# A change to a kernel

A Trainium2 kernel in raw Bass for eight cores. Each change is traced through the code before it is run; then its result is given, and at the end why.

## The inputs

The reference program's inputs, by name, type and shape, before any split over the cores:

~~~text
L0_attn_x: float32 [4, 4096, 1024]
L0_attn_qW: float32 [4, 256, 256]
L0_attn_qb: float32 [4, 256]
L0_attn_kW: float32 [4, 256, 256]
L0_attn_kb: float32 [4, 256]
L0_attn_vW: float32 [4, 256, 256]
L0_attn_vb: float32 [4, 256]
L0_attn_oW: float32 [4, 256, 256]
L0_attn_ob: float32 [4, 256]
L0_attn_J: float32 [1024]
L0_ffn_weight: float32 [1024, 1024]
L0_ffn_bias: float32 [1024]
L1_attn_Wq: float32 [1024, 1024]
L1_attn_bq: float32 [1024]
L1_attn_Wk: float32 [1024, 128]
L1_attn_bk: float32 [128]
L1_attn_Wv: float32 [1024, 128]
L1_attn_bv: float32 [128]
L1_attn_Wo: float32 [1024, 1024]
L1_attn_bo: float32 [1024]
L1_ffn_W_r: float32 [1024, 1024]
L1_ffn_W_k: float32 [1024, 1024]
L1_ffn_W_v: float32 [1024, 1024]
L1_ffn_mu_r: float32 [1024]
L1_ffn_mu_k: float32 [1024]
~~~

## The kernel

This version passes the check below. Parts that the changes do not touch are left out, as marked.

~~~python
import numpy as np
import ml_dtypes
import contextlib
import concourse.bass as bass
import concourse.mybir as mybir
from concourse.bass_utils import run_bass_kernel_spmd
F32 = mybir.dt.float32
BF16 = mybir.dt.bfloat16
F32R = mybir.dt.float32r
I32 = mybir.dt.int32
AF = mybir.ActivationFunctionType
ALU = mybir.AluOpType
AX = mybir.AxisListType
MAGIC = float(np.float32(1.5 * 2 ** 23))
D = 1024
SEQ = 4096
SPAN = 2176
NSL = SPAN // 128
# ... lines 19 to 26 left out
TILES = [(2048, 128), (0, 512), (512, 512), (1024, 512), (1536, 512)]
NT = len(TILES)
STEPS = [(T, c, hh, s) for T, (a, w) in enumerate(TILES) for c in range(8) for hh in (0, 1)
         for s in range(16 * w // 512)]
NST = len(STEPS)
SPP = [32 * w // 512 for a, w in TILES]
BASE = [sum(8 * SPP[t] for t in range(T)) for T in range(NT + 1)]
# ... lines 34 to 38 left out
def q_tile(i):
    return (i + 1) % NT
# ... lines 41 to 46 left out
def b_plan():
    plan = {e: {} for e in ("pe", "dve", "act", "pool", "sp")}
    def put(e, it, *what):
        plan[e].setdefault(it, []).append(what)
    def phase(T, p):
        return BASE[T] + 16 * p
    def half(at, name, T, j, nh):
        ic = 0
# ... lines 55 to 60 left out
        for nh in range(2):
# ... lines 62 to 71 left out
        for nh in range(2):
# ... lines 73 to 84 left out
    for nh in range(2):
# ... lines 86 to 94 left out
    for R in range(2, NT):
        T = R - 1
        for j in range(4):
            first(T, R, j, 2 * j)
            quantised(T, j, phase(R, 2 * j + 5) + 6, phase(R, 2 * j + 6) + 6)
            at = phase(R, 10 + 2 * j)
# ... lines 101 to 107 stand in the diff
    L = NT - 1
    B = BASE[L]
# ... lines 110 to 116 stand in the diff
    put("pool", E + 1, "wk")
    put("pool", E + 24, "w1o")
    put("pool", E + 75, "wr")
    def prep(i, at):
        for n, e in enumerate(at):
            put("pe", e, "pre", *i, n)
            put("dve" if n == 1 else "act", e + 0.5, "prev", *i, n)
    def last(j, o, z1, n1, q, z2, n2):
# ... lines 125 to 127 left out
        for nh in range(2):
# ... lines 129 to 139 left out
        for nh in range(2):
# ... lines 141 to 144 left out
        put("sp", n2, "y2", L, j)
    last(0, E + 5, E + 8.6, E + 15.2, E + 24.2, E + 42.4, E + 54)
    last(1, E + 9, E + 12.2, E + 19.2, E + 33.8, E + 55, E + 66.6)
# ... lines 148 to 161 stand in the diff
        for it in sorted(plan[e]):
            seq.setdefault(int(it) if it < whole[e] else it, []).extend(plan[e][it])
        plan[e] = seq
# ... lines 165 to 167 left out
           "r": (23.47, 22.27), "sga": (23.03, 23.46), "k": (24.52, 25.33),
           "relu": (23.46, 24.72), "sq": (27.60, 27.92), "v": (26.12, 27.78),
           "u": (28.07, 28.91)}
# ... lines 171 to 176 stand in the diff
          "pool": ("resl", "res", "r3", "mix", "sq", "z4", "r4"), "sp": ("tp", "at", "xt", "st")}
def c_plan():
    plan = {}
    for e, names in ENGINE.items():
        seq = []
        for t in range(NSL):
            for name in names:
                if name in PAIR_AT:
                    seq += [(8 * t + p + PAIR_AT[name], name, t, p) for p in range(8)]
                elif name in HALF_AT:
# ... lines 187 to 192 stand in the diff
    def __init__(self, nc, stack, known):
        self.nc, self.stack, self.known = nc, stack, known
        self.handles, self.n, self.value = {}, {}, {}
    def handle(self, sem):
        if sem not in self.handles:
            self.handles[sem] = self.stack.enter_context(self.nc.semaphore("S_" + sem))
            self.n[sem] = 0
        return self.handles[sem]
    def up(self, sem, *key, by=1):
        h = self.handle(sem)
        self.n[sem] += by
        self.value[(sem,) + key] = self.n[sem]
        return h, by
    def at(self, sem, *key):
        if self.known and (sem,) + key not in self.known:
            raise KeyError((sem,) + key)
        return self.handle(sem), self.known.get((sem,) + key, 1)
def build_program(known):
    nc = bass.Bass("TRN2", target_bir_lowering=False, dynamic_dma_scratch_size=8192)
    def din(name, shape, dt=F32):
        return nc.dram_tensor(name, shape, dt, kind="ExternalInput").ap()
# ... lines 214 to 227 left out
    MUR = din("MUR", [128, 8]); MUK = din("MUK", [128, 8])
    BANDM = din("BANDM", [128, 384], BF16)
# ... lines 230 to 235 left out
    Y2SP = nc.dram_tensor("Y2SP", [SPAN, D], BF16, kind="Internal").ap()
    YOUT = nc.dram_tensor("YOUT", [SPAN, D], F32, kind="ExternalOutput").ap()
    stack = contextlib.ExitStack()
    with (
        nc.sbuf_tensor("TY2", [128, 20000], F32) as TY2t,
        nc.sbuf_tensor("TY3", [128, 19456], F32) as TY3t,
        nc.sbuf_tensor("TE", [128, 20480], BF16) as TEt,
        nc.sbuf_tensor("TX", [128, 5120], F32) as TXt,
        nc.sbuf_tensor("BIASB", [128, 64], F32) as BIASB_t,
        nc.sbuf_tensor("SMALL", [128, 192], F32) as SMALL_t,
        nc.sbuf_tensor("IDB", [128, 128], BF16) as IDB_t,
        nc.psum_tensor("PALL", [128, 4096], F32) as PALL_t,
        stack,
        nc.Block() as block,
    ):
        C = Counts(nc, stack, known)
        up, at = C.up, C.at
        TY2 = TY2t.ap(); TY3 = TY3t.ap(); TE = TEt.ap(); TX = TXt.ap()
        BIASB = BIASB_t.ap(); SMALL = SMALL_t.ap(); PALL = PALL_t.ap(); IDB = IDB_t.ap()
        def bview(t, byte_off, cols):
            return t.bitcast(BF16)[:, byte_off // 2:byte_off // 2 + cols]
        def fview(t, byte_off, cols):
            return t.bitcast(F32)[:, byte_off // 4:byte_off // 4 + cols]
        def PB(b, a, n, dt=None):
            if dt is not None:
                return PALL.bitcast(dt)[:, 1024 * b + a: 1024 * b + a + n]
            return PALL[:, 512 * b + a: 512 * b + a + n]
# ... lines 263 to 295 left out
        WB = bview(TE, 0, 8 * D)
        def EXPS(m):
            return bview(TE, 16384, RING * 1024)[:, (m % RING) * 1024:(m % RING + 1) * 1024]
# ... lines 299 to 305 stand in the diff
        FBB = TX[:, 4096:5120]
        def ATT(T, c):
# ... lines 308 to 315 left out
        def DEN1(T, c):
            return fview(TY2, 77952 + (0 if T else c % 4 * 512), TILES[T][1])
        def XDQ(T, j):
            return bview(TE, 36864, 1024) if T == "w" and j % 2 else XD
# ... lines 320 to 326 stand in the diff
            return "tmm" if T == NT - 1 else "tdm"
        def PBANK(T, nh):
            return 4 + nh if T == NT - 1 else 7 - nh
# ... lines 330 to 332 left out
        def WFF(T):
            return WB if T < NT - 1 else FWB
        W1QB = bview(TY3, 0, 8 * D)
        W1KB = bview(TY3, 16384, D)
# ... lines 337 to 344 stand in the diff
            return TY3.bitcast(BF16)[p0:p0 + np_, 28672 + a:28672 + a + n]
        def V1(kc, n=1):
            return bview(TE, 32768 + kc * 256, n * 128)
        def Q1(c, a, n, p0=0, np_=128):
            return TY2.bitcast(BF16)[p0:p0 + np_, c * SPAN + a:c * SPAN + a + n]
# ... lines 350 to 352 left out
        WVB = bview(TY3, 0, 8 * D)
# ... lines 354 to 364 left out
        B1BB, EX, RL, DF, MF = (fview(TX, 4096 * k, D) for k in range(5))
# ... lines 366 to 369 left out
        BAND = bview(TY3, 72192, 384)
        def EDGES(hh):
            return bview(TY3, 72192 + 128 * hh, 512).rearrange("p (x c) -> p x c", c=256)[64 * hh:64 * hh + 64, :, 0:64]
        MU = fview(TY3, 72960, 16)
# ... lines 374 to 376 left out
            return SMALL[:, 32 + (t % 2) * 16 + a:32 + (t % 2) * 16 + a + n]
        UNITS = a_units()
# ... lines 379 to 395 stand in the diff
            if j:
                return (T, j - 1)
            return (T - 1, TILES[T - 1][1] // 128 - 1) if T else ("w", 7)
        @block.sync
        def _(y):
            y.dma_start(out=SMALL[:, 0:8], in_=JV).then_inc(*up("jload", by=16))
            y.dma_start(out=SMALL[:, 8:16], in_=KB4).then_inc(*up("kb4", by=16))
            y.dma_start(out=SMALL[:, 48:56], in_=KB4S).then_inc(*up("kb4s", by=16))
            y.dma_start(out=SMALL[:, 16:24], in_=QB4).then_inc(*up("qb4", by=16))
            y.wait_ge(*at("x0", 0))
            y.dma_start(out=VBST, in_=VBI.broadcast_to([128, D])).then_inc(*up("vbst", by=16))
            y.dma_start(out=OBST, in_=OBI.broadcast_to([128, D])).then_inc(*up("obst", by=16))
# ... lines 408 to 419 left out
            def q_load(g):
                T, c, hh = HEADS[g]
                a, w = TILES[T]
                for p in (0, 64):
                    y.dma_start(out=QB(g, w, p, 64), in_=QD[c, 64 * hh:64 * hh + 64, a:a + w]
                                ).then_inc(*up("ql%d" % (g % 4), g, by=16))
            y.wait_ge(*at("qst0", NT - 1))
            y.wait_ge(*at("qst1", NT - 1))
            for g in range(4):
                q_load(g)
            for dst, src_ap in ((BIASB[:, 32:40], B1Q), (BIASB[:, 40:41], B1K)):
                y.dma_start(out=dst, in_=src_ap).then_inc(*up("b1", by=16))
            y.wait_ge(*at("obd"))
            y.wait_ge(*at("aev", UIDX[("k", 7, 1)], 3))
# ... lines 434 to 439 stand in the diff
                        if k[0] >= 4:
                            y.wait_ge(*at("quant", "w", k[0] - 4))
                        y.dma_start(out=Z(k[0]), in_=FW[128 * k[0]:128 * k[0] + 128, :]
                                    ).then_inc(*up("zl%d" % (k[0] % 4), "w", k[0], by=16))
                    elif name == "t":
                        T, j = k
                        y.wait_ge(*at("quant", T, j))
                        if T == "w":
                            dst = WB.rearrange("p (c o) -> p c o", o=D)[:, :, 128 * j:128 * j + 128]
                        else:
                            dst = XDT(T, j).rearrange("p (c o) -> p c o", o=128)
# ... lines 451 to 454 left out
                        y.dma_start_transpose(dst, XDQ(T, j)).then_inc(*up("tdmw%d" % (j % 2) if T == "w" else "tdm", T, j, by=16))
                    elif name == "y2":
# ... lines 457 to 471 stand in the diff
                    T, c, hh = heads[n]
                    row = SUMD[16 * T + 2 * c + hh, 0:TILES[T][1]].unsqueeze(0)
                    y.wait_ge(*at("den", T, c, hh))
                    y.dma_start(out=row, in_=DEN1(T, c)[64 * hh:64 * hh + 1, :]
                                ).then_inc(*up("rowst%d" % hh, T, c, by=16))
                beside(n)
                if n - 2 in heads:
# ... lines 479 to 481 left out
                    y.dma_start(out=DEN1(T, c)[64 * hh:64 * hh + 64, :], in_=row.broadcast_to([64, TILES[T][1]])
                                ).then_inc(*up("spread%d" % (2 * (c % 2) + hh), T, c, by=16))
# ... lines 484 to 487 left out
                if s == HSP[T] - 1 and g + 4 < len(HEADS):
                    y.wait_ge(*at("sc", n))
                    q_load(g + 4)
# ... lines 491 to 502 stand in the diff
                    if 8 * t + p >= 9:
                        y.wait_ge(*at("pvm", (8 * t + p - 9) // 8, 0))
                        y.wait_ge(*at("pvm", (8 * t + p - 9) // 8, 1))
                    y.dma_start_transpose(PT(t, p).rearrange("p (x q) -> p x q", q=128), PX(t, p)
                                          ).then_inc(*up("ptl%d" % (p % 4), t, p, by=16))
                    continue
                if name == "at":
# ... lines 510 to 514 left out
                    y.dma_start_transpose(AT1.rearrange("p (c n) -> p c n", n=128), ATM1).then_inc(*up("ate", t, by=16))
# ... lines 516 to 528 left out
        def _(g):
            def table(dst, W_ap, sem):
                g.dma_start(out=dst, in_=W_ap).then_inc(*up(sem, by=16))
            def x_load(i):
                dst = bview(TE, 16384, 4096) if i % 2 == 0 else bview(TY3, 65536, 4096)
# ... lines 534 to 563 left out
            def weight(dst, W_ap, sem):
                g.dma_start(out=dst.rearrange("p (c n) -> p c n", c=8), in_=W_ap.rearrange("(c p) n -> p c n", p=128)
                            ).then_inc(*up(sem, by=16))
            def beside(it):
                for name, *k in BP["pool"].get(it, ()):
# ... lines 569 to 587 left out
                    elif name == "fwst":
                        g.wait_ge(*at("tdmw1", "w", 7))
                        g.wait_ge(*at("tdmw0", "w", 6))
                        g.dma_start(out=FWD, in_=WB).then_inc(*up("fwst", by=16))
                    elif name == "wld":
# ... lines 593 to 595 left out
                        if which == "o":
                            cols = slice(512 * nh[0], 512 * nh[0] + 512)
                            g.wait_ge(*at("wost"))
                            if T:
                                g.wait_ge(*at("fmm", T - 1, TILES[T - 1][1] // 128 - 1, nh[0]))
                            g.dma_start(out=WB.rearrange("p (c n) -> p c n", n=D)[:, :, cols], in_=wide[1][:, :, cols]
                                        ).then_inc(*up("wld%d" % nh[0], T, which, by=16))
# ... lines 603 to 614 stand in the diff
                        r0 = TILES[T][0] + 128 * j
                        g.dma_start(out=ZC(T, j), in_=XST[r0:r0 + 128, :]
                                    ).then_inc(*up("zx%d" % (j if T else 3), T, j, by=16))
                    elif name == "w1qkv":
                        g.wait_ge(*at("sc", BASE[4] + 2 * SPP[4] - 1))
                        weight(W1QB, W1Q, "w1q")
                        g.wait_ge(*at("sc", BASE[4] + 3 * SPP[4] - 1))
                        weight(W1KB, W1K, "w1k")
                        weight(W1VB, W1V, "w1v")
                        g.dma_start(out=B1VB, in_=B1V.broadcast_to([128, 128])).then_inc(*up("b1v", by=16))
                    elif name == "w1o":
                        g.wait_ge(*at("omm", NT - 1, 3, 1))
                        weight(W1OB, W1O, "w1o")
                    elif name == "wk":
                        g.wait_ge(*at("pv", NST - 1))
                        g.wait_ge(*at("xb", NT - 1, 3))
                        weight(WKB, WKT, "wk")
                    else:
                        g.wait_ge(*at("fmm", NT - 1, 3, 1))
# ... lines 634 to 649 stand in the diff
                    g.wait_ge(*at("resl%d" % (t % 2), t))
                    g.tensor_tensor(Z3(t), Z3(t), B1BB, ALU.add).then_inc(*up("res", t))
                elif name == "mix":
                    new, old = X3T(t)[:, :, 16:144], X3T(t)[:, :, 15:143]
                    d3, m3 = (f.rearrange("p (c x) -> p c x", x=128) for f in (DF, MF))
                    g.wait_ge(*at("xte%d" % (t % 2), t))
# ... lines 656 to 663 stand in the diff
                    for i, (dst, name_) in enumerate(((XR, "rmm"), (XK, "kmm"))):
                        if i:
                            g.wait_ge(*at("mix", t, 0))
# ... lines 667 to 672 left out
                        g.tensor_tensor(dst.rearrange("p (c x) -> p c x", x=128), m3, old, ALU.add
                                        ).then_inc(*up("mix", t, i))
                elif name in ("r3", "r4"):
                    col = 141 if name == "r3" else 157
# ... lines 677 to 694 left out
        def _(s):
            s.wait_ge(*at("jred"))
            s.activation(SMALL[:, 32:40], SMALL[:, 24:32], AF.Sin, accum_out=SMALL[:, 40:41]).then_inc(*up("sin"))
            for u, (kind, i, h) in enumerate(UNITS):
# ... lines 699 to 701 left out
                col = 0 if kind == "q" else 8 if i < 4 else 42
                for j in range(4):
                    oc = h + 2 * j
                    s.wait_ge(*at("amm", u, j))
                    if j == 0:
                        s.wait_ge(*at("bias"))
# ... lines 708 to 710 left out
                    s.activation(SQ(h, j, n), PB(4 * (u % 2) + j, 0, n), AF.Square,
                                 bias=BIASB[:, col + oc:col + oc + 1]).then_inc(*up("sq", u, j))
                s.wait_ge(*at("ssum", u))
# ... lines 714 to 719 stand in the diff
                        s.wait_ge(*at("tmm", T, j))
# ... lines 721 to 746 stand in the diff
                beside(m)
                s.wait_ge(*at("sc", m))
                if m >= RING:
                    s.wait_ge(*at("pv", (m - RING) | 1))
                s.activation(EXPS(m), PB(2 * (m % 3), 0, 1024), AF.Exp, scale=0.125).then_inc(*up("exp", m))
# ... lines 752 to 760 stand in the diff
                        c = 2 * p + hh
                        if hh == 0 and 8 * t + p >= 4:
                            s.wait_ge(*at("ptl%d" % (p % 4), t if p > 3 else t - 1, (p - 4) % 8))
                        op = s.activation(PX(t, p)[:, hh * 384:hh * 384 + 384], PB(2 * (p % 2) + hh, 0, 384), AF.Exp,
                                          bias=NEGM(t, c, 1), scale=1.0, accum_out=DEN(t, 8 * hh + p, 1))
                    op.then_inc(*up("ex", t, p))
# ... lines 767 to 790 left out
        def _(v):
# ... lines 792 to 834 left out
            for u, (kind, i, h) in enumerate(UNITS):
# ... lines 836 to 876 left out
                col = 0 if kind == "q" else 8 if i < 4 else 42
# ... lines 878 to 891 left out
                for j in range(4):
                    oc = h + 2 * j
                    dst = KB(oc, 512 * i, n) if kind == "k" else QS(h, j, n)
# ... lines 895 to 931 left out
            def add_half(name, T, j, nh, mm, base_ready):
# ... lines 933 to 935 left out
                v.tensor_tensor(zh, PB(PBANK(T, nh), 0, 512), zh, ALU.add).then_inc(*up(name, T, j, nh))
            def stats(name, T, j, base, done):
                for nh in range(2):
                    v.wait_ge(*at(name, T, j, nh))
# ... lines 940 to 945 stand in the diff
                        quant(T, j, 0 if name == "qa" else 1)
                    elif name == "z1":
                        add_half("z1", T, j, k[0], "omm", ("xb", T, j))
# ... lines 949 to 955 left out
                    elif name == "z2":
                        add_half("z2", T, j, k[0], "fmm", ("xf", T, j))
# ... lines 958 to 977 stand in the diff
                            v.wait_ge(*at("y2sp", *prev_chunk(T, j)))
                        v.tensor_scalar(Y2O(T, j), ZC(T, j), SMALL[:, 172:173], SMALL[:, 173:174], ALU.subtract, ALU.mult
                                        ).then_inc(*up("n2", T, j))
            def head_out(T, c, hh):
# ... lines 982 to 984 left out
                v.wait_ge(*at("pv", HEND(T, c, hh)))
                v.tensor_scalar(DEN1(T, c)[lo:lo + 1, :], PB(6 + hh, 0, w)[64:65, :], SHIFT[64:65, :], None, ALU.mult
                                ).then_inc(*up("den", T, c, hh))
                v.tensor_scalar(NUM1(T, c)[lo:lo + 64, :], PB(6 + hh, 0, w)[0:64, :], SHIFT[0:64, :], None, ALU.mult
                                ).then_inc(*up("hd", T, c, hh))
            def pair_out(T, c):
# ... lines 991 to 999 left out
                elif old >= 0:
                    v.wait_ge(*at("omm", old // 8 + 1, 3, 1))
# ... lines 1002 to 1009 left out
                    pair_out(*pairs[n])
                beside(n)
# ... lines 1012 to 1021 stand in the diff
                    if t >= 2 and p == 0:
                        v.wait_ge(*at("ex", t - 2, 7))
                    v.tensor_reduce(NEGM(t, 2 * p, 2), s_, AX.X, ALU.max, negate=True).then_inc(*up("mx", t, p))
                elif name == "na":
                    nh, = k
                    if nh == NA_FIRST:
                        v.wait_ge(*at("ex", t, 7))
# ... lines 1029 to 1078 left out
        def _(t):
# ... lines 1080 to 1082 left out
            for u, (kind, i, h) in enumerate(UNITS):
# ... lines 1084 to 1096 left out
                for j in range(4):
                    if u >= 2:
                        t.wait_ge(*at("aev", u - 2, j))
                    dst = PB(4 * (u % 2) + j, 0, n)
# ... lines 1101 to 1110 left out
            bank = {4: ("exp", NST - 3), 5: ("exp", NST - 3), 6: ("aev", NU - 1, 3), 7: ("aev", NU - 1, 3)}
            def free(b):
                if bank[b]:
                    t.wait_ge(*at(*bank[b]))
# ... lines 1115 to 1129 left out
            def pv(m):
# ... lines 1131 to 1144 left out
                op.then_inc(*up("pv", m + 1))
                if last:
                    bank[6 + hh] = ("hd", T, c, hh)
            def product(name, T, j, nh, ics, lhs, weight, done):
# ... lines 1149 to 1151 left out
                for ic in range(*ics):
                    op = t.matmul(PB(b, 0, 512), lhs(ic), weight[:, ic * D + nh * 512:ic * D + nh * 512 + 512],
                                  start=(ic == 0), stop=(ic == 7))
# ... lines 1155 to 1160 stand in the diff
                        nh, *ics = part
                        if ics[0] == 0:
                            t.wait_ge(*at("wld%d" % nh, T, "o"))
# ... lines 1164 to 1167 left out
                    elif name == "t":
                        t.wait_ge(*at("quant", T, j))
                        t.wait_ge(*at("idb"))
                        free(4)
                        for c in range(8):
# ... lines 1173 to 1209 stand in the diff
                            t.wait_ge(*at("wld%d" % nh, T, "f"))
                            t.wait_ge(*at(TEV(T), T, j))
                        product("fmm", T, j, nh, ics, lambda ic: XDT(T, j)[:, 128 * ic:128 * ic + 128], WFF(T), "z2")
            t.wait_ge(*at("aev", NU - 2, 3))
            for n in range(NST + 8):
# ... lines 1215 to 1218 left out
                if n % 2 and 5 <= n < NST + 4:
                    pv(n - 5)
                beside(n)
# ... lines 1222 to 1232 stand in the diff
                free(b_)
                for ic in range(8):
                    op = t.matmul(PB(b_, 0, 512), lhs[:, 128 * ic:128 * ic + 128],
                                  weight[:, ic * D + nh * 512:ic * D + nh * 512 + 512], start=(ic == 0), stop=(ic == 7))
# ... lines 1237 to 1244 stand in the diff
                    if whole:
                        for hh in (0, 1):
                            t.matmul(PB(2 * p + hh, 0, 384), IDB, BAND, start=True, stop=False, skip_group_check=True)
# ... lines 1248 to 1262 left out
                elif name == "pv":
                    nh, = k
                    b_ = DENSE[(name, t_, nh)]
# ... lines 1266 to 1284 left out
                elif name == "k":
                    nh, = k
                    t.wait_ge(*at("mix", t_, 1))
                    t.wait_ge(*at("wk"))
                    b_ = DENSE[(name, t_, nh)]
# ... lines 1290 to 1294 left out
                    op.then_inc(*up("kmm", t_, nh))
                    bank[b_] = ("relu", t_, nh)
                else:
# ... lines 1298 to 1304 stand in the diff
def build():
    return build_program(build_program({})[1])[0]
def make_inputs(core, inp):
# ... lines 1308 to 1318 left out
    band = np.where((j >= i) & (j <= i + 255), 0.0, -1e30).astype(np.float32)
# ... lines 1320 to 1368 left out
~~~

## The check

Each version is built for the chip and then run in the instruction-level simulator with its race detector on. The run must end, and the outputs must be finite and agree with the reference within bounds. A version can fail by a data race, a semaphore race, a deadlock, NaN or inf, wrong values, a read of memory that it has not written, or a refusal by the build. The simulator fills memory that was never written with NaN and refuses most reads of bytes that still belong to an earlier tile.

## Change 1, to the kernel above

~~~diff
--- before.py
+++ after.py
@@ -101,7 +101,7 @@
             end = R == NT - 1 and j == 3
             second(T, R, j, 8 + 2 * j, phase(R, 9 + 2 * j) + 18.5, *((at + 3, at + 5, at + 6) if end else
                                                                       (at + 6, at + 9, at + 12)))
-            put("pool", at + (7 if end else 16), "xld", R, j)
+            put("pool", phase(R, 14) + 4 if end else at + 16, "xld", R, j)
         for nh in range(2):
             put("pool", phase(R, 6 + nh) + 19, "wld", T, "f", nh)
             put("pool", phase(R, 14 + nh) + 19, "wld", R, "o", nh)
@@ -110,7 +110,7 @@
     put("pool", B + 100, "w1qkv")
     put("sp", phase(L, 13) + 9, "x2", 4)
     put("sp", phase(L, 14) + 13, "x2", 0)
-    put("sp", phase(L, 15) + 9, "x2", 1)
+    put("sp", NST + 7.5, "x2", 1)
     E = NST + 8
     put("pool", E, "wld", L, "f")
     put("sp", E + 1, "x2", 2)
@@ -148,14 +148,10 @@
     last(2, E + 14, E + 16.2, E + 23.2, E + 45.4, E + 67.6, E + 70.6)
     last(3, E + 18, E + 20.2, E + 32.8, E + 58, E + 71.6, E + 76)
     prep((4, -1), [E + 0.5 * n for n in range(10)])
-    prep((0, -1), [E + e for e in (13.5, 17.5, 21.7, 23.5, 25.3, 27, 28.8, 30.6, 32.4, 38)])
-    prep((1, -1), [E + 40 + 2.1 * n for n in range(10)])
-    prep((2, -1), [E + 62.1 + 1.8 * n for n in range(10)])
-    for j in range(4):
-        e = E + 80 + 5 * j
-        put("pe", e, "yt", L, j)
-        put("act", e + 0.4, "yte", L, j)
-        prep((3, j), [e + 0.5 + 0.45 * n for n in range(10)])
+    prep((0, -1), [E + e for e in (4.6, 4.65, 4.7, 4.75, 4.8, 13.5, 17.5, 21.7, 23.5, 25.3)])
+    prep((1, -1), [E + e for e in (27, 28.8, 30.6, 32.4, 38, 40, 41.5, 43, 48, 49.5)])
+    put("sp", E + 50, "band")
+    put("sp", E + 55, "b1o")
     whole = {"pe": NST + 8, "dve": NST + 13, "act": NST, "pool": 0, "sp": NST + 8}
     for e in plan:
         seq = {}
@@ -171,6 +167,9 @@
 CHUNK_AT = {"resl": 4.14, "res": 8.97, "at": 10.43, "st3": 15.85, "r3": 17.52, "n3": 16.99,
             "xt": 17.96, "mix": 23.53, "sg1": 25.57, "sg2": 25.88, "z4": 34.31, "st4": 33.73,
             "r4": 36.52, "n4": 34.74, "st": 38.74}
+LATE_AT = {"x2": 8.2, "wv": (12.6, 16.4)}
+LATE = [(0.5 + 0.75 * n, 2, oc) for n, oc in enumerate(range(10))]
+LATE += [(9.3 + 0.8 * n, 3, oc) for n, oc in enumerate((2, 3, 4, 5, 6, 7, 8, 9, 0, 1))]
 ENGINE = {"pe": ("s", "pv", "o", "r", "k", "v"),
           "dve": ("mx", "na", "z3", "st3", "n3", "u", "st4", "n4"),
           "act": ("ex", "sga", "sg1", "sg2", "relu"),
@@ -187,6 +186,15 @@
                     seq += [(8 * t + HALF_AT[name][nh], name, t, nh) for nh in (0, 1)]
                 else:
                     seq.append((8 * t + CHUNK_AT[name], name, t))
+        for at, i, oc in LATE:
+            if e == "pe":
+                seq.append((at, "pre", i, -1, oc))
+            elif e == ("dve" if oc == 1 else "act"):
+                seq.append((at + 0.5, "prev", i, -1, oc))
+        if e == "sp":
+            seq.append((LATE_AT["x2"], "x2", 3))
+        elif e == "pool":
+            seq += [(LATE_AT["wv"][nh], "wv", nh) for nh in (0, 1)]
         plan[e] = [w[1:] for w in sorted(seq)]
     return plan
 class Counts:
@@ -299,7 +307,10 @@
         OBB = fview(TE, 28672, 1024)
         def QB(g, w, p0=0, np_=128):
             return TE[p0:p0 + np_, 16384 + g % 4 * 512:16384 + g % 4 * 512 + w]
+        LASTB = (NT - 1, TILES[-1][1] // 128 - 1)
         def ZC(T, j):
+            if (T, j) == LASTB:
+                return fview(TY3, 49152, 1024)
             return Z(3 if T == 0 else j)
         def Z(j):
             return TX[:, (j % 4) * 1024:(j % 4 + 1) * 1024]
@@ -320,7 +331,11 @@
         def XDT(T, j):
             return bview(TE, 38912, 1024) if T < NT - 1 and j % 2 else bview(TY2, 73856, 1024)
         def Y2O(T, j):
-            return bview(TE, 36864, 1024) if T < NT - 1 else bview(TY2, 51200 + 2048 * j, 1024)
+            if T < NT - 1:
+                return bview(TE, 36864, 1024)
+            return bview(TY2, (51200, 53248, 75904, 65664)[j], 1024)
+        def Y2S(T, j):
+            return ("y2last" if T == NT - 1 and j > 1 else "y2sp"), T, j
         def TEV(T):
             return "teva" if T == NT - 1 else "tdm"
         def read(T):
@@ -337,8 +352,10 @@
         W1VB = bview(TY3, 18432, D)
         XLAST = bview(TY3, 20480, D)
         B1VB = fview(TY3, 22528, 128)
+        def X2T(i):
+            return XLAST if i == 4 else bview(TX, 12288, 4096) if i == 3 else bview(TY3, 24576 + 8192 * i, 4096)
         def X2(i, ic, a, n):
-            t = bview(TY3, 24576 + 8192 * i, 4096) if i < 4 else XLAST
+            t = X2T(i)
             w = 512 if i < 4 else 128
             return t[:, ic * w + a:ic * w + a + n]
         def K1(a, n, p0=0, np_=128):
@@ -379,17 +396,15 @@
         NU = len(UNITS)
         UIDX = {u: i for i, u in enumerate(UNITS)}
         BP = b_plan()
-        PREP = [(i, -1, oc) for i in (4, 0, 1, 2) for oc in range(10)]
-        for j in range(4):
-            PREP += [(NT - 1, j, "yt")] + [(3, j, oc) for oc in range(10)]
+        PREP = [(i, -1, oc) for i in (4, 0, 1) for oc in range(10)]
         pbank = {w: n % 4 for n, w in enumerate(PREP)}
         def part_of(i, j):
             return (0, TILES[q_tile(i)][1]) if j < 0 else (128 * j, 128)
         def readout(w):
-            return ("yte",) + w[:2] if w[2] == "yt" else ("prevv" if w[2] == 1 else "prev",) + w
+            return ("prevv" if w[2] == 1 else "prev",) + w
         CP = c_plan()
-        DENSE = {w: (4, 5, 6, 7)[n % 4] for n, w in enumerate(w for w in CP["pe"] if w[0] in ("pv", "o", "r", "k", "v"))}
-        LASTB = (NT - 1, TILES[-1][1] // 128 - 1)
+        DENSE = {w: (4, 5, 6, 7)[n % 4] for n, w in enumerate(w for w in CP["pe"] if w[0] in ("pv", "o", "r", "k", "v", "pre"))}
+        pbank.update({w[1:]: b for w, b in DENSE.items() if w[0] == "pre"})
         def prev_chunk(T, j):
             if T == "w":
                 return ("w", j - 1) if j else None
@@ -434,6 +449,13 @@
             y.dma_start(out=OBB, in_=OBD.broadcast_to([128, D])).then_inc(*up("obb", by=16))
             y.wait_ge(*at("aev", NU - 1, 3))
             y.dma_start(out=FBB, in_=FB.broadcast_to([128, D])).then_inc(*up("fbb", by=16))
+            def x2_load(i):
+                a, w = TILES[q_tile(i)]
+                y.wait_ge(*at(*Y2S(q_tile(i), w // 128 - 1)))
+                if i != 3:
+                    y.wait_ge(*at("sc", BASE[4] + (4 + i if i < 4 else 3) * SPP[4] - 1))
+                y.dma_start_transpose(X2T(i).rearrange("p (c n) -> p c n", n=w), Y2SP[a:a + w, :]
+                                      ).then_inc(*up("x2_%d" % i, by=16))
             def beside(it):
                 for name, *k in BP["sp"].get(it, ()):
                     if name == "fw":
@@ -457,15 +479,17 @@
                         T, j = k
                         r0 = TILES[T][0] + 128 * j
                         y.wait_ge(*at("n2", T, j))
-                        y.dma_start(out=Y2SP[r0:r0 + 128, :], in_=Y2O(T, j)).then_inc(*up("y2sp", T, j, by=16))
+                        y.dma_start(out=Y2SP[r0:r0 + 128, :], in_=Y2O(T, j)).then_inc(*up(*Y2S(T, j), by=16))
                     elif name == "x2":
-                        i, = k
-                        a, w = TILES[q_tile(i)]
-                        y.wait_ge(*at("y2sp", q_tile(i), w // 128 - 1))
-                        y.wait_ge(*at("sc", BASE[4] + (4 + i if i < 4 else 3) * SPP[4] - 1))
-                        y.dma_start_transpose((bview(TY3, 24576 + 8192 * i, 4096) if i < 4 else XLAST
-                                               ).rearrange("p (c n) -> p c n", n=w), Y2SP[a:a + w, :]
-                                              ).then_inc(*up("x2_%d" % i, by=16))
+                        x2_load(*k)
+                    elif name == "band":
+                        y.wait_ge(*at("omm", NT - 1, 3, 1))
+                        y.dma_start(out=BAND, in_=BANDM).then_inc(*up("band", by=16))
+                        y.dma_start(out=MU[:, 0:8], in_=MUR).then_inc(*up("mu", by=16))
+                        y.dma_start(out=MU[:, 8:16], in_=MUK).then_inc(*up("mu", by=16))
+                    elif name == "b1o":
+                        y.wait_ge(*at("n2", NT - 1, 0))
+                        y.dma_start(out=B1BB, in_=B1O.broadcast_to([128, D])).then_inc(*up("b1o", by=16))
             heads = {HEND(T, c, hh) + 5: (T, c, hh) for T, c, hh in HEADS}
             for n in range(NST + 8):
                 if n in heads:
@@ -491,12 +515,11 @@
             for it in BP["sp"]:
                 if it >= NST + 8:
                     beside(it)
-            y.wait_ge(*at("y2sp", *LASTB))
-            y.dma_start(out=B1BB, in_=B1O.broadcast_to([128, D])).then_inc(*up("b1o", by=16))
-            y.dma_start(out=BAND, in_=BANDM).then_inc(*up("band", by=16))
-            y.dma_start(out=MU[:, 0:8], in_=MUR).then_inc(*up("mu", by=16))
-            y.dma_start(out=MU[:, 8:16], in_=MUK).then_inc(*up("mu", by=16))
+            y.wait_ge(*at("y2sp", NT - 1, 1))
             for name, t, *k in CP["sp"]:
+                if name == "x2":
+                    x2_load(t)
+                    continue
                 if name == "tp":
                     p, = k
                     y.wait_ge(*at("ex", t, p))
@@ -603,12 +626,16 @@
                         else:
                             g.wait_ge(*(at("omm", T, TILES[T][1] // 128 - 1, nh[0]) if T < NT - 1 else at("pv", NST - 1)))
                             for n in nh or (0, 1):
+                                if T == NT - 1:
+                                    g.wait_ge(*at("wld%d" % n, T, "o"))
                                 cols = slice(512 * n, 512 * n + 512)
                                 g.dma_start(out=wide[0][:, :, cols], in_=wide[2][:, :, cols]
                                             ).then_inc(*up("wld%d" % n, T, which, by=16))
                     elif name == "xld":
                         T, j = k
-                        if T > 1 or T == 1 and j == 3:
+                        if (T, j) == LASTB:
+                            g.wait_ge(*at("sc", BASE[4] + 7 * SPP[4] - 1))
+                        elif T > 1 or T == 1 and j == 3:
                             g.wait_ge(*at("y2sp", T - 1, j if T > 1 else 0))
                         else:
                             g.wait_ge(*at("quant", "w", 4 + j if T else 7))
@@ -634,16 +661,21 @@
                         weight(WRB, WRT, "wr")
             for it in BP["pool"]:
                 beside(it)
-            g.wait_ge(*at("y2sp", *LASTB))
+            g.wait_ge(*at("y2sp", NT - 1, 1))
             g.wait_ge(*at("pre", *PREP[-1]))
-            weight(WVB, WVT, "wv")
             g.memset(X3T(1)[:, :, 143:144], 0.0).then_inc(*up("x3zero"))
             for name, t, *k in CP["pool"]:
-                if name == "resl":
+                if name == "wv":
+                    cols = slice(512 * t, 512 * t + 512)
+                    for oc in range(2 + 4 * t, 6 + 4 * t):
+                        g.wait_ge(*at("pre", 3, -1, oc))
+                    g.dma_start(out=WVB.rearrange("p (c n) -> p c n", n=D)[:, :, cols],
+                                in_=WVT[:, cols].rearrange("(c p) n -> p c n", p=128)).then_inc(*up("wv%d" % t, by=16))
+                elif name == "resl":
                     if t >= 2:
                         g.wait_ge(*at("n3", t - 2))
-                    else:
-                        g.wait_ge(*at("pre", *PREP[-1]))
+                    if t == 2:
+                        g.wait_ge(*at("y2last", *LASTB))
                     g.dma_start(out=Z3(t), in_=Y2SP[128 * t:128 * t + 128, :]).then_inc(*up("resl%d" % (t % 2), t, by=16))
                 elif name == "res":
                     g.wait_ge(*at("b1o"))
@@ -656,8 +688,7 @@
                     g.wait_ge(*at("xte%d" % ((t - 1) % 2), t - 1) if t else at("x3zero"))
                     g.tensor_copy(X3T(t)[:, :, 15:16], X3T(t - 1)[:, :, 143:144]).then_inc(*up("edge", t))
                     g.wait_ge(*at("edge", t))
-                    if t:
-                        g.wait_ge(*at("mix", t - 1, 1))
+                    g.wait_ge(*(at("mix", t - 1, 1) if t else at("pre", *LATE[-1][1:2], -1, LATE[-1][2])))
                     g.tensor_tensor(d3, new, old, ALU.subtract).then_inc(*up("dif", t))
                     g.wait_ge(*at("dif", t))
                     g.wait_ge(*at("mu"))
@@ -714,6 +745,19 @@
                 s.activation(SQ(h, 0, n), SQ(h, 0, n), AF.Ln, bias=BIASB[:, 62:63]).then_inc(*up("sqln", u))
                 s.wait_ge(*at("sqln", u))
                 s.activation(SQ(h, 0, n), SQ(h, 0, n), AF.Exp, scale=-0.5).then_inc(*up("rn", u))
+            def project_out(T, j, oc):
+                x, w = part_of(T, j)
+                a = TILES[q_tile(T)][0] + x
+                s.wait_ge(*at("pre", T, j, oc))
+                s.wait_ge(*at("b1"))
+                if oc == 0:
+                    dst, col = K1(128 + a, w), 40
+                else:
+                    dst, col = Q1(oc - 2, a, w), 30 + oc
+                    if (T, j, oc) == PREP[2]:
+                        s.wait_ge(*at("hd", NT - 1, 7, 1))
+                s.activation(dst, PB(pbank[(T, j, oc)], 0, w), AF.Identity, bias=BIASB[:, col:col + 1]
+                             ).then_inc(*up("prev", T, j, oc))
             def beside(it):
                 for name, T, j, *k in BP["act"].get(it, ()):
                     if name == "tev":
@@ -721,26 +765,7 @@
                         s.wait_ge(*at("fmm", *prev_chunk(T, j), 1))
                         s.activation(XDT(T, j), PB(4, 0, 1024, BF16), AF.Copy).then_inc(*up("teva", T, j))
                         continue
-                    if name == "yte":
-                        s.wait_ge(*at("yt", T, j))
-                        s.activation(bview(TY3, 24576 + 8192 * 3, 4096).rearrange("p (c n) -> p c n", n=512)
-                                     [:, :, 128 * j:128 * j + 128],
-                                     PB(pbank[(T, j, "yt")], 0, 1024, BF16).rearrange("p (c n) -> p c n", n=128),
-                                     AF.Copy).then_inc(*up("yte", T, j))
-                        continue
-                    oc, = k
-                    x, w = part_of(T, j)
-                    a = TILES[q_tile(T)][0] + x
-                    s.wait_ge(*at("pre", T, j, oc))
-                    s.wait_ge(*at("b1"))
-                    if oc == 0:
-                        dst, col = K1(128 + a, w), 40
-                    else:
-                        dst, col = Q1(oc - 2, a, w), 30 + oc
-                        if (T, j, oc) == PREP[2]:
-                            s.wait_ge(*at("hd", NT - 1, 7, 1))
-                    s.activation(dst, PB(pbank[(T, j, oc)], 0, w), AF.Identity, bias=BIASB[:, col:col + 1]
-                                 ).then_inc(*up("prev", T, j, oc))
+                    project_out(T, j, *k)
             s.wait_ge(*at("cv"))
             s.activation(BIASB[:, 59:60], BIASB[:, 63:64], AF.Exp).then_inc(*up("shift"))
             for m in range(NST):
@@ -752,9 +777,10 @@
             for it in BP["act"]:
                 if it >= NST:
                     beside(it)
-            s.wait_ge(*at("y2sp", *LASTB))
             for name, t, *k in CP["act"]:
-                if name == "ex":
+                if name == "prev":
+                    project_out(t, *k)
+                elif name == "ex":
                     p, = k
                     s.wait_ge(*at("mx", t, p))
                     for hh in (0, 1):
@@ -940,6 +966,21 @@
                     op = v.bn_stats(SMALL[:, base + 6 * nh:base + 6 * nh + 6], ZC(T, j)[:, nh * 512:nh * 512 + 512])
                 chain(op)
                 v.bn_aggr(SMALL[:, base + 12:base + 14], SMALL[:, base:base + 12]).then_inc(*up(done, T, j))
+            def values_out(T, j):
+                x, w = part_of(T, j)
+                if (T, j, 1) == PREP[1]:
+                    v.wait_ge(*at("sc", NST - 1))
+                    v.wait_ge(*at("y2sp", NT - 2, 3))
+                    v.memset(K1(0, 128), 0.0)
+                    v.memset(K1(128 + SPAN, 128), 0.0)
+                    v.memset(V1(0), 0.0)
+                    v.memset(V1(1 + NSL), 0.0).then_inc(*up("pads"))
+                    v.wait_ge(*at("b1v"))
+                v.wait_ge(*at("pre", T, j, 1))
+                v.tensor_tensor(V1(1 + 4 * T + x // 128, w // 128).rearrange("p (c d) -> p c d", d=128),
+                                PB(pbank[(T, j, 1)], 0, w).rearrange("p (c d) -> p c d", d=128),
+                                B1VB.unsqueeze(1).broadcast_to([128, w // 128, 128]), ALU.add
+                                ).then_inc(*up("prevv", T, j, 1))
             def beside(it):
                 for name, T, j, *k in BP["dve"].get(it, ()):
                     if name in ("qa", "qb"):
@@ -958,20 +999,7 @@
                     elif name == "st2":
                         stats("z2", T, j, 160, "r2v")
                     elif name == "prev":
-                        x, w = part_of(T, j)
-                        if (T, j, 1) == PREP[1]:
-                            v.wait_ge(*at("sc", NST - 1))
-                            v.wait_ge(*at("y2sp", NT - 2, 3))
-                            v.memset(K1(0, 128), 0.0)
-                            v.memset(K1(128 + SPAN, 128), 0.0)
-                            v.memset(V1(0), 0.0)
-                            v.memset(V1(1 + NSL), 0.0).then_inc(*up("pads"))
-                            v.wait_ge(*at("b1v"))
-                        v.wait_ge(*at("pre", T, j, 1))
-                        v.tensor_tensor(V1(1 + 4 * T + x // 128, w // 128).rearrange("p (c d) -> p c d", d=128),
-                                        PB(pbank[(T, j, 1)], 0, w).rearrange("p (c d) -> p c d", d=128),
-                                        B1VB.unsqueeze(1).broadcast_to([128, w // 128, 128]), ALU.add
-                                        ).then_inc(*up("prevv", T, j, 1))
+                        values_out(T, j)
                     elif name == "n2":
                         v.wait_ge(*at("r2", T, j))
                         if T < NT - 1 and prev_chunk(T, j)[0] != "w":
@@ -1012,10 +1040,11 @@
             for it in BP["dve"]:
                 if it >= NST + 13:
                     beside(it)
-            v.wait_ge(*at("y2sp", *LASTB))
             NA_FIRST = 0 if HALF_AT["na"][0] < HALF_AT["na"][1] else 1
             for name, t, *k in CP["dve"]:
-                if name == "mx":
+                if name == "prev":
+                    values_out(t, k[0])
+                elif name == "mx":
                     p, = k
                     s_ = PALL[:, 1024 * (p % 2):1024 * (p % 2) + 1024].rearrange("p (b x) -> p b x", x=512)[:, :, 0:384]
                     v.wait_ge(*at("s1", t, p))
@@ -1155,6 +1184,19 @@
                 if ics[1] == 8:
                     op.then_inc(*up(name, T, j, nh))
                     bank[b] = (done, T, j, nh)
+            def project(T, j, oc):
+                a, w = part_of(T, j)
+                dst = PB(pbank[(T, j, oc)], 0, w)
+                for x in range(0, w, 128 if oc == 1 else w):
+                    for ic in range(8):
+                        if oc == 1:
+                            op = t.matmul(dst[:, x:x + 128], X2(T, ic, a + x, 128),
+                                          W1VB[:, 128 * ic:128 * ic + 128], start=(ic == 0), stop=(ic == 7))
+                        else:
+                            lhsT = (W1KB[:, 128 * ic:128 * ic + 128] if oc == 0 else
+                                    W1QB[:, D * ic + 128 * (oc - 2):D * ic + 128 * (oc - 1)])
+                            op = t.matmul(dst, lhsT, X2(T, ic, a, w), start=(ic == 0), stop=(ic == 7))
+                op.then_inc(*up("pre", T, j, oc))
             def beside(it):
                 for name, T, j, *part in BP["pe"].get(it, ()):
                     if name == "o":
@@ -1173,37 +1215,18 @@
                             op = t.transpose(PB(4, c * 128, 128, BF16), XD[:, c * 128:c * 128 + 128], IDB)
                         op.then_inc(*up("tmm", T, j))
                         bank[4] = (TEV(T), T, j)
-                    elif name == "yt":
-                        n = PREP.index((T, j, "yt"))
-                        t.wait_ge(*at("n2", T, j))
-                        t.wait_ge(*at(*readout(PREP[n - 4])))
-                        for c in range(8):
-                            op = t.transpose(PB(pbank[PREP[n]], c * 128, 128, BF16), Y2O(T, j)[:, c * 128:c * 128 + 128],
-                                             IDB)
-                        op.then_inc(*up("yt", T, j))
                     elif name == "pre":
                         oc, = part
                         n = PREP.index((T, j, oc))
                         if oc == 0:
-                            t.wait_ge(*(at("x2_%d" % T) if j < 0 else at("yte", NT - 1, j)))
+                            t.wait_ge(*at("x2_%d" % T))
                         if n < 3:
                             t.wait_ge(*at(("w1k", "w1v", "w1q")[oc]))
                         if n >= 4:
                             t.wait_ge(*at(*readout(PREP[n - 4])))
                         elif n == 0:
                             t.wait_ge(*at("exp", NST - 1))
-                        a, w = part_of(T, j)
-                        dst = PB(pbank[PREP[n]], 0, w)
-                        for x in range(0, w, 128 if oc == 1 else w):
-                            for ic in range(8):
-                                if oc == 1:
-                                    op = t.matmul(dst[:, x:x + 128], X2(T, ic, a + x, 128),
-                                                  W1VB[:, 128 * ic:128 * ic + 128], start=(ic == 0), stop=(ic == 7))
-                                else:
-                                    lhsT = (W1KB[:, 128 * ic:128 * ic + 128] if oc == 0 else
-                                            W1QB[:, D * ic + 128 * (oc - 2):D * ic + 128 * (oc - 1)])
-                                    op = t.matmul(dst, lhsT, X2(T, ic, a, w), start=(ic == 0), stop=(ic == 7))
-                        op.then_inc(*up("pre", T, j, oc))
+                        project(T, j, oc)
                     else:
                         nh, *ics = part
                         if ics[0] == 0:
@@ -1222,11 +1245,10 @@
             for it in BP["pe"]:
                 if it >= NST + 8:
                     beside(it)
-            t.wait_ge(*at("y2sp", *LASTB))
             t.wait_ge(*at("band"))
             t.wait_ge(*at("pads"))
-            t.wait_ge(*at("prev", 3, 3, 9))
-            t.wait_ge(*at("prevv", 3, 3, 1))
+            t.wait_ge(*at("prev", *PREP[-1]))
+            t.wait_ge(*at("prevv", 1, -1, 1))
             bank[6] = ("hd", NT - 1, 7, 0)
             bank[7] = ("hd", NT - 1, 7, 1)
             def square(b_, name, t_, nh, lhs, weight, done):
@@ -1237,8 +1259,19 @@
                 op.then_inc(*up(name, t_, nh))
                 bank[b_] = done
             for name, t_, *k in CP["pe"]:
-                if name == "s":
+                if name == "pre":
+                    b_ = DENSE[(name, t_, *k)]
+                    free(b_)
+                    t.wait_ge(*at("x2_%d" % t_))
+                    project(t_, *k)
+                    bank[b_] = readout((t_, *k))
+                elif name == "s":
                     p, = k
+                    if (t_, p) == (6, 0):
+                        for i in (2, 3):
+                            t.wait_ge(*at("prev", i, -1, 9))
+                            t.wait_ge(*at("prev", i, -1, 0))
+                            t.wait_ge(*at("prevv", i, -1, 1))
                     if 8 * t_ + p >= 2:
                         t.wait_ge(*at("ex", t_ if p > 1 else t_ - 1, (p - 2) % 8))
                     whole = t_ == 0 and p < 2
@@ -1298,7 +1331,7 @@
                     nh, = k
                     t.wait_ge(*at("sq2", t_, 0))
                     t.wait_ge(*at("sq2", t_, 1))
-                    t.wait_ge(*at("wv"))
+                    t.wait_ge(*at("wv%d" % nh))
                     square(DENSE[(name, t_, nh)], "vmm", t_, nh, KA, WVB, ("u", t_, nh))
         values = C.value
     return nc, values
~~~

### Trace

1. Hunks in order.
- Plans: `xld` of (4,3) moves to phase(4,14)+4, and `x2` 1 to NST+7.5. `prep` keeps i = 4, 0, 1; the `yt`/`yte` route goes. `band` and `b1o` become sp items at E+50 and E+55.
- `LATE` puts the projections of i = 2, 3, x2 load 3 and the two `wv` halves into the c plan.
- Memory: `ZC` of (4,3) goes to TY3 49152..53248 and X2T(3) to TX 12288..20480. Y2O(4,·) goes to TY2 51200, 53248, 75904, 65664. New semaphore `y2last` serves (4,2) and (4,3).
- Banks: PREP has 30 entries on banks 0..3; late ones share 4..7 through `DENSE`.
- sp, pool, act, dve, pe: five `y2sp LASTB` waits go. sp and pool get `y2sp (4,1)`; pool `resl` gets `y2last` at t == 2; mix 0 gets `pre`; s(6,0) gets the late readouts; `vmm` gets `wv0`/`wv1`. `wld` f of tile 4 also waits for `wld` o.

2. ZC(4,3) in TY3. The last tile has 32 steps per c (SPP = 32·512/512), so BASE[4]+7·32−1 is the last score step of c = 6. The older waits free 24576 after 4 values of c, 32768 after 5 and 40960 after 6. At 8192 bytes per c, 49152 is c = 6, free after 7. `g.wait_ge(*at("sc", BASE[4] + 7 * SPP[4] - 1))` is that point. X2T(2) ends at 49152 and K1 begins at byte 57344, so neither touches 49152..53248.

3. Semaphore zx3: can the earlier load to (4,3) satisfy the wait for (3,3)? Tile 3's o products, and so its z1 additions, come before its f products on the tensor queue. The next user of a product's bank waits for its z1 or z2 first, so z1(3,3) lies behind the score step named above; z1 depends on `xb`. The exact zx3 wait is left out, but the printed chain orders its consumer first.

4. X2T(3), TX 12288..20480, covers Z(3), FBB, DF and MF. The load waits for `y2last` (4,3) = 32, the full total of two stores. FBB's last use is xf(4,3), then z2, n2 and the store, so it is over. Z(3) was last used by (3,3), since ZC(4,3) has left it. Rows (4,0) and (4,1) of Y2SP are not under `y2last`, but sp passes `y.wait_ge(*at("y2sp", NT - 1, 1))` first, the final value of that semaphore. DF and MF are written at mix 0, which waits for `pre` (3,-1,1), the last entry of LATE: 9.3 + 9·0.8 = 16.5. All projections of tile 3 precede that.

5. Partial counts. Two stores in flight on one semaphore would make an intermediate value unsafe; the Trainium skill's DMA page says only the full increment shows that data landed. For `y2sp` the waits during tile 4 are for (3,3), and sp performs its own at E+1, before issuing (4,0) near E+54; DVE does so before its own n2(4,0). For `y2last` only 32 is awaited.

6. WVB over W1QB, both TY3 0..16384 with row pitch 1024. Half 0 replaces columns 0..511, read by oc 2..5; half 1 columns 512..1023, oc 6..9. The loop `range(2 + 4 * t, 6 + 4 * t)` awaits exactly those of i = 3. Projections of i = 2 precede them on PE, which completes matmuls in program order. Each half has its own semaphore; v waits for `wv%d`.

7. PSUM. PREP n = 0..29 takes banks 0..3; the last four readouts are ACT's oc 6..9 of i = 1, covered by `prev` PREP[-1] before the first s. DENSE starts pre(2,-1,0) in bank 4, whose record is z2(4,3,0); 5 likewise has z2(4,3,1); 6 and 7 get `hd`. Every dense user frees its bank and sets a new record. Keys agree: DENSE holds ("pre",2,-1,oc), pbank (2,-1,oc).

8. Data for attention. Tile i = 0 supplies chunks 0..3, i = 1 4..7, i = 2 8..11, i = 3 12..15, i = 4 16. Chunk t reads K1 128t..128t+383 in padded columns, so chunk 7 is first to need chunk 8. The wait stands at s(6,0). For i = 3 ACT's order is 2..9, 0, and both 9 and 0 are awaited; `prevv` too. Chunk 0 and on need i = 0, 1: `prev` PREP[-1], `prevv` (1,-1,1).

9. Deadlock. E items: pre(0,0..4) at E+4.6..4.8 need readouts of n−4, at E+5.3 at the latest on ACT; PE's first o is E+5. DVE's (0,1) is at E+5.15, before z1 at E+8.6. c plan: x2 at 8.2 precedes pre 3 at 9.3; wv at 12.6 follows oc 5 at 11.7, and at 16.4 follows oc 9 at 14.9; mix 0 at 23.53. Consumers lie later than producers. The offsets for o and z3 are left out, so the bank turns near 12..17 cannot be fully run.

10. Early band and b1o. BAND and MU occupy TY3 72192..73024, loaded after `omm` (4,3,1). B1BB is Z(0) = ZC(4,0), loaded after n2(4,0), its last reader. PE waits for band, pool for b1o and mu.

11. Y2O. (4,0) and (4,1) keep 51200 and 53248; sp and pool wait for their stores before the c stage. (4,2) at 75904 lies between XDT (ends 75904) and DEN1 (77952). Could n2(4,2) overwrite something PE still reads, such as XD before t(4,3)? XD's address and NUM1's are left out, so nothing printed shows an overlap. (4,3) is at 65664; it ends at 67712, clear of XDT at 73856.

12. Removed waits on ACT, DVE and PE. DVE has issued n2(4,3) before the c loop and PE fmm(4,3). What could remain is a store still reading Y2O(4,2) or (4,3) while an early c buffer is written. Those buffers' addresses are left out. `resl` t = 0, 1 reads rows 0..255 of tile 1, long stored; t = 2 waits for the last store, which serves every later row.

13. Names. No printed reader of `wv`, `yt`, `yte` or `y2sp` (4,2..3) survives; the 'else' branch for v still sees only v because pre is tested first.

14. Weighing. No printed line gives a failure. The riskiest new access whose line is visible is x2 load 3 into TX, closed by `y.wait_ge(*at(*Y2S(q_tile(i), w // 128 - 1)))` and the `pre` wait at mix 0. What stays open is overlap of Y2O(4,2) or the early c buffers with unseen regions; a fault there would be a data race. The forecast is a pass, with that reserve.

Verdict before the run: it passes the check (chance of passing: 64 in 100).

### Result

The version passed the check. It also gave the right result on a Trainium2 chip.

## Why change 1 passed

A near version failed with a semaphore race:

~~~text
SemaphoreRace: PE (I-20037) waits for semaphore $177 S_wld0 >= 144, which can be met by Pool (I-1820) (incremented it to 144) and also by Pool (I-1847) (incremented it to 160): on hardware the wait may pass after either.
~~~

From that version to this one:

~~~diff
--- before.py
+++ after.py
@@ -627,4 +627,6 @@
                             g.wait_ge(*(at("omm", T, TILES[T][1] // 128 - 1, nh[0]) if T < NT - 1 else at("pv", NST - 1)))
                             for n in nh or (0, 1):
+                                if T == NT - 1:
+                                    g.wait_ge(*at("wld%d" % n, T, "o"))
                                 cols = slice(512 * n, 512 * n + 512)
                                 g.dma_start(out=wide[0][:, :, cols], in_=wide[2][:, :, cols]
~~~

The version holds because the weight loads of tile 4 stay ordered. Each `wld0` load adds 16, so o and f of tiles 0 to 4 bring it to 16, 32, up to 144 for o of tile 4 and 160 for f.

For T below 4 the f load waits for `omm`, whose product waited for o. For tile 4 it waits for `at("pv", NST - 1)` instead. In the near version Pool could issue the f load while the o load was in flight, and PE's `wld0 >= 144` could be met by I-1820 or I-1847, as the message says.

The added `g.wait_ge(*at("wld%d" % n, T, "o"))` makes Pool see 144 before it issues f. The rule is on the Trainium skill's DMA page too: two DMAs in flight on one semaphore can pass a wait before the first has landed. PE could then have read `WB` half loaded (not run).

The first kernel lacks this line and passed. There `xld` (4,3) stood between the loads with its wait for `y2sp` (3,3); the change moves it ahead of both and drops that wait. Likely that load's place between them was the protection, not the dropped wait, but no printed line proves it orders the o load's completion.

The trace in hindsight. The forecast was right, but the deciding line was only listed in step 1 and never followed; step 14 named the TX load as riskiest.

Step 5, "the waits during tile 4 are for (3,3)", is false: `xld` (4,0) to (4,2) wait for (3,0) to (3,2), and x2 loads 4, 0 and 1 for (0,0), (1,3) and (2,3). It applied the partial-count rule to `y2sp` and `y2last`, not to `wld`.

Step 9's "at E+5.3 at the latest" is only a loose bound: the latest readout needed is (0,-1,0), at E+4.6+0.5 = E+5.1. Its "Consumers lie later than producers" holds for the c plan items it lists, not for the E items: pre (0,-1,4), at E+4.8, waits for that readout.

Steps 3, 9, 11 and 12 rested partly on left-out lines. The pass settles steps 11 and 12's doubts for the checker; the chip run gave the right result.

To carry over. When a change moves or removes a wait between two DMA loads that count on one semaphore, check that the second load's issue is still ordered after the first load's full count, or after each wait for that count, especially where their destinations differ.
